# A change to a kernel

A Trainium2 kernel in raw Bass. Each change is traced through the code before it is run; then its result is given, and at the end why.

## The inputs

The reference program's inputs, by name, type and shape:

~~~text
x: float32 [16, 112, 256]
ctx_1024: float32 [16, 375, 256]
L0_xattn_Wq: float32 [256, 256]
L0_xattn_bq: float32 [256]
L0_xattn_Wk: float32 [256, 256]
L0_xattn_bk: float32 [256]
L0_xattn_Wv: float32 [256, 256]
L0_xattn_bv: float32 [256]
L0_xattn_Wo: float32 [256, 256]
L0_xattn_bo: float32 [256]
L0_ffn_classifier_weight: float32 [40, 256]
L0_ffn_e_score_correction_bias: float32 [40]
L0_ffn_gate_up_proj: float32 [40, 256, 256]
L0_ffn_down_proj: float32 [32, 256, 128]
L1_xattn_Wq: float32 [256, 256]
L1_xattn_bq: float32 [256]
L1_xattn_Wk: float32 [256, 256]
L1_xattn_bk: float32 [256]
L1_xattn_Wv: float32 [256, 256]
L1_xattn_bv: float32 [256]
L1_xattn_Wp: float32 [256, 256]
L1_xattn_bp: float32 [256]
L1_ffn_w_gate: float32 [704, 256]
L1_ffn_w_up: float32 [704, 256]
L1_ffn_w_down: float32 [256, 704]
~~~

## The kernel

This version passes the check below. Parts that the changes do not touch are left out, as marked.

~~~python
import numpy as np
import concourse.bass as bass
from concourse import mybir
from contextlib import ExitStack
F32 = mybir.dt.float32
F16 = mybir.dt.float16
U32 = mybir.dt.uint32
ALU = mybir.AluOpType
ACT = mybir.ActivationFunctionType
AX_X = mybir.AxisListType.X
B, S, D = 16, 112, 256
M = 375
KC = 125
NJ = M // KC
H, HD = 16, 16
C2 = D // 128
PAIRS = H // 2
GT, GI = 4, 4
ER, EZ, TOPK, EI = 32, 8, 6, 128
ET = ER + EZ
ESCALE = 2.5
CH = 8
CB = B // CH
CT = CB * S
FI = 704
FCH = [128] * 5 + [64]
NR = 4
# ... lines 28 to 34 stand in the diff
PRED = 1.0 - 2.0 ** -22
MAGIC = 1.5 * 2.0 ** 22
TURNS = [(w, [(a, c, 128 * (a - a0)) for a in range(a0, a1)]) for w in (0, 1) for c in range(C2) for a0, a1 in ((0, 4), (4, 6))]
TURNS += [(2, [(a, c, 256 * (c - c0) + 128 * a) for c in range(c0, c1) for a in (0, 1)])
          for c0, c1 in ((0, 2), (2, 4), (4, 5), (5, 6))]
def wait_from(eng, sem, value):
    if not isinstance(value, int) or value > 0:
        eng.wait_ge(sem, value)
class Chain:
    def __init__(self, eng, sem):
        self.eng, self.sem, self.base, self.i, self.per, self.k = eng, sem, 0, None, 0, 0
    def enter(self, i, per):
        self.i, self.per, self.k = i, per, 0
    def leave(self, trips):
        assert self.k == self.per, f"{self.k} links in a pass, not {self.per}"
        self.base += trips * self.per
        self.i, self.k = None, 0
    def link(self, ins):
        ins.then_inc(self.sem, 1)
        self.k += 1
        if self.i is None:
            self.base += 1
            self.k = 0
            self.eng.wait_ge(self.sem, self.base)
        else:
            self.eng.wait_ge(self.sem, self.i * self.per + (self.base + self.k))
class Tally:
# ... lines 62 to 66 left out
    def step(self, n=1):
        self.eng.reg_add(self.reg, self.reg, n)
def build(nc, x, ctxT, attn, wc, ebias, powers, wgu, wdn, fg, fu, fd, out):
    ctx = ExitStack()
    with ctx:
        def sb(name, shape, dt=F32):
            return ctx.enter_context(nc.sbuf_tensor(name, shape, dt))
        def sem(name):
            return ctx.enter_context(nc.semaphore(name))
        kscr = nc.dram_tensor("kscr", (B, 2, D, M), F16, kind="Internal").ap()
        qscr = nc.dram_tensor("qscr", (B, 2, D, S), F16, kind="Internal").ap()
        X = sb("X", [S, B * D])
# ... lines 79 to 97 left out
        Kp = sb("Kp", [128, NR * PAIRS * M], F16)
        Qz = sb("Qz", [128, NR * PAIRS * 2 * S], F16)
        Vx = [sb(f"Vx{p}", [128, NJ, H, 32]) for p in (0, 1)]
        Prs = sb("Pr", [128, 2, NJ, H, S])
        Pr = [Prs[:, p] for p in (0, 1)]
        ext = sb("ext", [128, H])
        mm16 = sb("mm16", [128, 2 * H], F16)
        mT = sb("mT", [128, S], F16)
        Ot = sb("Ot", [128, GT, S])
        den = sb("den", [128, H])
        Oq = sb("Oq", [128, D])
        On = sb("On", [128, C2, S])
        xT2 = sb("xT2", [128, C2, B * S])
        wc_sb = sb("wc_sb", [128, C2, ET])
        eb_sb = sb("eb_sb", [128, ET])
        W = sb("W", [128, B * ET])
        r8 = sb("r8", [128, B * 8])
        top, rsum, above, zw, zb = (sb(n, [128, B]) for n in ("top", "rsum", "above", "zw", "zb"))
        wgu_sb = [sb(f"wgu{p}", [128, C2, 2 * EI]) for p in range(NE)]
        wdn_sb = [sb(f"wdn{p}", [128, D]) for p in range(NE)]
        pow_sb = sb("pow_sb", [1, ER // 2])
        onecol = sb("onecol", [128, 1])
        used = sb("used", [128, ER])
        used1 = sb("used1", [1, ER])
        words = sb("words", [1, 2])
# ... lines 123 to 129 stand in the diff
        spare = Pr[0][:, :, :, :].rearrange("r j h q -> r (j h q)")
        probs, biased, gt, eq, cu, c2 = (spare[0:S, B * ET * n:B * ET * (n + 1)].rearrange("q (b e) -> q b e", e=ET)
                                         for n in range(6))
        spare1 = Pr[1][:, :, :, :].rearrange("r j h q -> r (j h q)")
        hfirst, hrest = ([spare1[:, CT * (2 * n + p):CT * (2 * n + p + 1)] for p in (0, 1)] for n in (0, 1))
        sg, hf, qh = (spare1[:, FI * n:FI * (n + 1)] for n in range(3))
        xq = spare1[:, 3 * FI:3 * FI + D]
        xqT = spare1[:, 3 * FI + D:3 * FI + D + C2 * S].rearrange("p (c q) -> p c q", c=C2)
        hT = spare1[:, 3 * FI + D + C2 * S:3 * FI + D + (C2 + 6) * S].rearrange("p (c q) -> p c q", c=6)
        kfull = [spare1[:, CH * CT + C2 * M * n:CH * CT + C2 * M * (n + 1)].rearrange("p (c m) -> p c m", c=C2)
                 for n in (0, 1)]
        at = 3 * FI + D + (C2 + 6) * S
        qrh, qch = (spare1[:, at + FI * n:at + FI * (n + 1)] for n in range(2))
        at += 2 * FI
# ... lines 144 to 150 stand in the diff
        first_weights_loaded = sem("first_weights_loaded")
        x_loaded = sem("x_loaded")
        weights_loaded = sem("weights_loaded")
        ident_ready = sem("ident_ready")
        constants_set = sem("constants_set")
        dve_link = sem("dve_link")
        bias_added = sem("bias_added")
        stats_ready = sem("stats_ready")
        padding_set = sem("padding_set")
        experts_done = sem("experts_done")
        ctx_loaded = [sem(f"ctx_loaded{p}") for p in (0, 1)]
        x_normalised = sem("x_normalised")
        x_is_turned = sem("x_is_turned")
        xT_copied = sem("xT_copied")
        keys_projected = sem("keys_projected")
        queries_projected = sem("queries_projected")
        keys_high_ready = sem("keys_high_ready")
        keys_low_ready = sem("keys_low_ready")
        queries_high_ready = sem("queries_high_ready")
        queries_low_ready = sem("queries_low_ready")
        split_stored = [sem(f"split_stored{p}") for p in (0, 1)]
        kq_loaded = [sem(f"kq_loaded{r}") for r in range(NR)]
        values_ctx_loaded = [sem(f"values_ctx_loaded{p}") for p in (0, 1)]
# ... lines 174 to 189 left out
        values_normalised = sem("values_normalised")
        values_are_turned = sem("values_are_turned")
        router_x_normalised = sem("router_x_normalised")
        router_x_turned = sem("router_x_turned")
        router_xT_copied = sem("router_xT_copied")
        logits_ready = sem("logits_ready")
        logits_shifted = sem("logits_shifted")
        tokens_routed = sem("tokens_routed")
        experts_xT_copied = sem("experts_xT_copied")
        router_exps_ready = sem("router_exps_ready")
        gate_up_weights_loaded = [sem(f"gate_up_weights_loaded{p}") for p in range(NE)]
        down_weights_loaded = [sem(f"down_weights_loaded{p}") for p in range(NE)]
        used_by_token = sem("used_by_token")
        used_by_chunks = sem("used_by_chunks")
        mask_ready = sem("mask_ready")
        first_gate_up_ready = sem("first_gate_up_ready")
        first_silu_ready = sem("first_silu_ready")
        first_gated = sem("first_gated")
        first_down_ready = sem("first_down_ready")
        first_added = sem("first_added")
        rest_gate_up_ready = sem("rest_gate_up_ready")
        rest_silu_ready = sem("rest_silu_ready")
        rest_gated = sem("rest_gated")
# ... lines 213 to 218 stand in the diff
        h_gated = sem("h_gated")
        xq_ready = sem("xq_ready")
        xq_is_turned = sem("xq_is_turned")
        xqT_copied = sem("xqT_copied")
        x_scales_ready = sem("x_scales_ready")
        x_divided = sem("x_divided")
        x_rounded = sem("x_rounded")
        h_scales_ready = sem("h_scales_ready")
        h_divided = sem("h_divided")
        h_rounded = sem("h_rounded")
        ffn_gate_ready = sem("ffn_gate_ready")
        ffn_up_ready = sem("ffn_up_ready")
        ffn_silu_ready = sem("ffn_silu_ready")
        hq_ready = sem("hq_ready")
        hq_is_turned = sem("hq_is_turned")
        hqT_copied = sem("hqT_copied")
        ffn_down_ready = sem("ffn_down_ready")
        ffn_added = sem("ffn_added")
        out_stored = sem("out_stored")
        silu_table_loaded = sem("silu_table_loaded")
        block = ctx.enter_context(nc.Block())
        NW0, NW = 16 * 3, 16 * (4 + 7 + 3)
        def kslot(s):
# ... lines 242 to 249 left out
        def _(sp):
            for par in (0, 1):
                sp.sem_inc(split_stored[par], 16)
            def load_ctx(b, par):
                sp.dma_start(ctx_sb[par][:, :, :],
                             ctxT[bass.ds(b, 1)].rearrange("b (c p) m -> p (b c) m", p=128)).then_inc(ctx_loaded[par], 16)
# ... lines 256 to 276 left out
            for n, w in enumerate((fg, fu)):
                sp.dma_start(fq[:, 6 * D * n:6 * D * n + 5 * D].rearrange("p (t d) -> p t d", d=D),
                             w[0:640, :].rearrange("(t p) d -> p t d", p=128)).then_inc(ffn_weights_loaded, 16)
                sp.dma_start(fq[0:64, 6 * D * n + 5 * D:6 * D * (n + 1)], w[640:704, :]).then_inc(ffn_weights_loaded, 16)
            sp.dma_start(fq[:, 12 * D:12 * D + 2 * FI].rearrange("p (t d) -> p t d", d=FI),
                         fd.rearrange("(t p) d -> p t d", p=128)).then_inc(ffn_weights_loaded, 16)
            def store_keys(b, n, par):
                for ready in (keys_high_ready, keys_low_ready):
                    sp.wait_ge(ready, n)
                sp.dma_start(kscr[bass.ds(b, 1)].rearrange("b s (c p) m -> p (b s c) m", p=128),
                             ksp[par][:, :, :, :].rearrange("p s c m -> p (s c) m")).then_inc(split_stored[par], 16)
            def store_queries(b, n, par):
                for ready in (queries_high_ready, queries_low_ready):
                    sp.wait_ge(ready, n)
                sp.dma_start(qscr[bass.ds(b, 1)].rearrange("b s (c p) m -> p (b s c) m", p=128),
                             qsp[par][:, :, :, :].rearrange("p s c m -> p (s c) m")).then_inc(split_stored[par], 16)
            for l in (0, 1):
# ... lines 294 to 296 left out
                def load_kq(b):
                    k0, q0 = b % NR * PAIRS * M, b % NR * PAIRS * 2 * S
                    for s in range(3):
                        kd = kscr[b, kslot(s)].rearrange("(p r) m -> r p m", r=32)
                        sp.dma_start(Kp[32 * s:32 * s + 32, k0:k0 + PAIRS * M].rearrange(
                            "r (p m) -> r p m", p=PAIRS), kd).then_inc(kq_loaded[b % NR], 16)
                        for a in (0, 1):
                            qd = qscr[b, qslot(s)].rearrange("(p a r) m -> a r p m", a=2, r=HD)[a]
                            r0 = 32 * s + HD * a
                            sp.dma_start(Qz[r0:r0 + HD, q0:q0 + PAIRS * 2 * S].rearrange(
                                "r (p a q) -> r p a q", p=PAIRS, a=2)[:, :, a, :], qd).then_inc(kq_loaded[b % NR], 16)
                def flatten(b):
                    sp.wait_ge(maxima_copied, B * l + b + 1)
                    q0 = b % NR * PAIRS * 2 * S
                    for part in (0, 1):
                        sp.dma_start(Qz[96 + part:97 + part, q0:q0 + PAIRS * 2 * S].rearrange("o (h q) -> o h q", q=S),
# ... lines 313 to 381 left out
            with sp.Fori(0, B) as i:
                sp.wait_ge(ffn_added, i + 1)
                sp.dma_start(out[bass.ds(i, 1)].rearrange("b q d -> q (b d)"), X[:, bass.ds(i * D, D)]).then_inc(out_stored, 16)
            sp.wait_ge(out_stored, 16 * B)
        @block.gpsimd
        def _(pool):
            nc.gpsimd.memset(onecol[:, :], 1.0).then_inc(constants_set, 1)
            nc.gpsimd.memset(warm[:, :], 0.0).then_inc(constants_set, 1)
            nc.gpsimd.memset(ident[:, :], 0.0).then_inc(ident_ready, 1)
            nc.gpsimd.memset(ident16[:, :], 0.0).then_inc(ident_ready, 1)
            pool.wait_ge(ident_ready, 2)
            for m in (ident, ident16):
                nc.gpsimd.affine_select(out=m[:, :], in_=m[:, :], compare_op=ALU.not_equal, fill=1.0, base=0,
                                        pattern=[[-1, 128]], channel_multiplier=1).then_inc(ident_ready, 1)
            for p in (0, 1):
                nc.gpsimd.memset(Vx[p][:, :, :, :], 1.0).then_inc(padding_set, 1)
            nc.gpsimd.memset(Qz[:, :], 0.0).then_inc(padding_set, 1)
            pool.wait_ge(padding_set, 3)
            nc.gpsimd.memset(Kp[96:128, :], 1.0).then_inc(padding_set, 1)
            pool.wait_ge(padding_set, 4)
            nc.gpsimd.memset(fq[64:128, 5 * D:6 * D], 0.0).then_inc(padding_set, 1)
            nc.gpsimd.memset(fq[64:128, 11 * D:12 * D], 0.0).then_inc(padding_set, 1)
            pool.wait_ge(padding_set, 6)
            nc.gpsimd.memset(fq[:, 12 * D + 2 * FI:18 * D], 0.0).then_inc(padding_set, 1)
            def add_bias(l):
                pool.wait_ge(x_normalised, B * l + B)
                with pool.Fori(0, B) as i:
                    xb = X[:, bass.ds(i * D, D)]
# ... lines 410 to 415 stand in the diff
                    nc.gpsimd.tensor_tensor(ksp[par][:, 1, :, :], kfull[par], ksp[par][:, 0, :, :],
                                            ALU.subtract).then_inc(keys_low_ready, 1)
            add_bias(1)
            G = nc.gpsimd
            def over(dst, src, factor, nb, done):
                blk = lambda t: t[0:S, 0:16 * nb].rearrange("p (b e) -> p b e", e=16)
                G.tensor_tensor(blk(dst), blk(src), factor[0:S, :].rearrange("p (b o) -> p b o", o=1).broadcast_to(
                    [S, nb, 16]), ALU.mult).then_inc(done, 1)
            def x_over(i):
                pool.wait_ge(x_scales_ready, i + 1)
                wait_from(pool, xq_ready, i)
                over(qrx, xn[0], rcx, NX, x_divided)
            def x_back(i, par):
                pool.wait_ge(x_rounded, i + 1)
                wait_from(pool, xq_is_turned, i)
                over(xq, qrx, scx[par], NX, xq_ready)
            def h_over(i):
                pool.wait_ge(h_scales_ready, i + 1)
                wait_from(pool, hq_ready, i)
                over(qrh, hf, rch, NH, h_divided)
            def h_back(i, par):
                pool.wait_ge(h_rounded, i + 1)
                wait_from(pool, hq_is_turned, i)
# ... lines 439 to 459 left out
        def _(pe):
# ... lines 461 to 474 left out
            for l in (0, 1):
                g0 = B * l
# ... lines 477 to 497 left out
                turn_x(g0, 0)
                turn_x(g0 + 1, 1)
                project_queries(g0, 0)
                with pe.Fori(0, B // 2 - 1) as i:
                    for k in (1, 2):
                        g = i * 2 + (g0 + k)
# ... lines 504 to 509 left out
                project_queries(g0 + B - 1, 1)
# ... lines 511 to 514 left out
                pe.wait_ge(queries_low_ready, g0 + B + 1)
                pe.wait_ge(keys_low_ready, g0 + B + 1)
                pe.wait_ge(keys_high_ready, g0 + B + 1)
                pe.wait_ge(queries_high_ready, g0 + B + 1)
                def score_rows(g, p):
                    if g * PAIRS + p >= 2:
                        pe.wait_ge(row_maximum_taken, g * PAIRS + p - 1)
                    if p == 1 and g > 0:
                        pe.wait_ge(maxima_copied, g)
                    k0, q0 = (g % NR * PAIRS + p) * M, (g % NR * PAIRS + p) * 2 * S
# ... lines 525 to 528 left out
                def score_cols(g, k):
# ... lines 530 to 534 left out
                    for u in (0, 1):
                        p = 2 * t + u
                        k0, q0 = (g % NR * PAIRS + p) * M + j * KC, (g % NR * PAIRS + p) * 2 * S
# ... lines 538 to 574 left out
                def project_values(g, j, c):
                    if j == 0 and c == 0:
                        pe.wait_ge(values_ctx_loaded[g % 2], 16 * (B // 2 * l + (g - g0) // 2 + 1))
# ... lines 578 to 593 left out
                for b in range(-1, B):
                    g = g0 + b
                    if 0 <= b < B - 1:
                        keys_here(b + 1)
                    rows, cols, sums = iter(range(PAIRS)), iter(range(NJ * GT)), iter(range(GT))
                    values = iter([(j, c) for j in range(NJ) for c in range(C2)])
                    for step in (PE_FIRST if b < 0 else PE_ORDER).split():
                        if step == "R" and b < B - 1:
                            score_rows(g + 1, next(rows))
                        elif step in ("V", "W") and b < B - 1:
                            project_values(g + 1, *next(values))
                            if step == "W":
                                values_begun = g + 2
                        elif step == "M" and b < B - 1:
                            turn_maxima(g + 1)
                        elif step == "C":
                            score_cols(g, next(cols))
                        elif step == "A":
                            sum_values(g, next(sums))
                        elif step == "S" and b > 0:
                            turn_sums(g - 1)
                        elif step == "T" and b > 0:
                            turn_values(g - 1)
                        elif step == "O" and b > 0:
                            project_out(g - 1)
                            outs_begun = g
                turn_sums(g0 + B - 1)
                turn_values(g0 + B - 1)
                project_out(g0 + B - 1)
                outs_begun = g0 + B
                if l == 0:
# ... lines 625 to 638 left out
                    def logits(b, par):
                        pe.wait_ge(router_xT_copied, b + 1)
                        for c in range(C2):
                            last = mm(psf[0:S, bass.ds(b * LGW + LG0, ET)], xT[par][:, c, :], wc_sb[:, c, :],
# ... lines 643 to 667 left out
                    def gate_up(e, c, bank, done):
                        for half_ in (0, 1):
                            for q in range(C2):
                                last = mm(ps[:, bank, half_ * CT:(half_ + 1) * CT],
                                          wgu_sb[e % NE][:, q, EI * half_:EI * half_ + EI],
                                          xT2[:, q, c * CT:(c + 1) * CT], start=(q == 0), stop=(q == C2 - 1))
# ... lines 674 to 688 left out
                        if e >= 2:
                            pe.wait_ge(first_added, e - 1)
                        down(e, hfirst[e % 2], 4 + e % 2, first_down_ready)
                    def rest_gate_up(e, c):
                        gate_up(e, c, 2 + c % 2, rest_gate_up_ready)
                    def rest_down(e, c):
                        rest_n.step()
                        n = rest_n.now()
                        pe.wait_ge(rest_gated, n)
                        pe.wait_ge(rest_added, n)
                        down(e, hrest[c % 2], 6 + c % 2, rest_down_ready)
                    first_gate_up(0)
                    pe.wait_ge(keys_high_ready, 2 * B + 1)
                    for e in range(ER):
                        with pe.If(in_rest(e)):
                            for c in range(1, CH):
                                rest_gate_up(e, c)
                                if c == 1:
                                    first_down(e)
                                else:
                                    rest_down(e, c - 1)
                            first_gate_up(e + 1)
                            rest_down(e, CH - 1)
# ... lines 712 to 718 stand in the diff
                for a, c, col in pieces:
                    if w < 2:
                        src, r, n = fq[0:FCH[a], (6 * w + a) * D + 128 * c:(6 * w + a) * D + 128 * c + 128], 128, FCH[a]
                    else:
                        at = 12 * D + a * FI + 128 * c
                        src, r, n = fq[:, at:at + FCH[c]], FCH[c], 128
                    last = nc.tensor.transpose(ps[0:r, k % 2, col:col + n], src, ident[0:n, 0:n])
                last.then_inc(weights_turned, 1)
            pe.wait_ge(weights_copied, len(TURNS))
            def turn_xq(i):
                pe.wait_ge(xq_ready, i + 1)
                for c in range(C2):
                    last = nc.tensor.transpose(ps[:, 4, c * S:(c + 1) * S], xq[0:S, 128 * c:128 * c + 128], ident[0:S, 0:S])
                last.then_inc(xq_is_turned, 1)
            def gate_or_up(w, bank, done):
                for half_ in (0, 1):
                    for c in range(C2):
                        last = mm(ps[0:S, bank + half_, 0:FI // 2], xqT[:, c, :],
                                  w[:, c, half_ * (FI // 2):(half_ + 1) * (FI // 2)],
                                  start=(c == 0), stop=(c == C2 - 1))
                last.then_inc(done, 1)
            def turn_h(i):
                pe.wait_ge(hq_ready, i + 1)
# ... lines 742 to 777 left out
        def _(act):
# ... lines 779 to 790 left out
            for l in (0, 1):
                g0 = B * l
# ... lines 793 to 809 left out
                x_turned(g0, 0)
                x_turned(g0 + 1, 1)
                queries_high(g0, 0, 0)
                with act.Fori(0, B // 2 - 1) as i:
                    for k in (1, 2):
                        g = i * 2 + (g0 + k)
# ... lines 816 to 821 left out
                queries_high(g0 + B - 1, B // 2 - 1, 1)
# ... lines 823 to 838 left out
                    A(Vx[g % 2][0:KC, 2, :, 0:HD], ps[0:KC, 7, 0:D].rearrange("r (h d) -> r h d", d=HD),
                      ACT.Copy).then_inc(values_copied, 1)
                def values_turned(g):
                    act.wait_ge(values_are_turned, g + 1)
                    for c in range(C2):
                        last = A(On[:, c, :], ps[:, 7, D + S * c:D + S * (c + 1)], ACT.Identity, bias=bv_sb[l][:, c:c + 1])
                    last.then_inc(values_biased, 1)
                def sums_out(g):
                    act.wait_ge(values_summed, g + 1)
                    A(Ot[:, :, :].rearrange("r t q -> r (t q)"), ps[:, 6, 0:GT * S], ACT.Copy).then_inc(sums_copied, 1)
                values_out(g0)
                last_values_out(g0)
                for b in range(B):
                    g, units = g0 + b, iter(range(NJ * GT))
                    for step in ACT_ORDER.split():
                        if step == "exp":
                            exps(g, next(units))
                        elif step == "values" and b < B - 1:
                            values_out(g + 1)
                        elif step == "last" and b < B - 1:
                            last_values_out(g + 1)
                        elif step == "turned" and b > 0:
                            values_turned(g - 1)
                        elif step == "sums":
# ... lines 863 to 868 stand in the diff
                        for par in (0, 1):
                            n = i * 2 + (par + 1)
                            act.wait_ge(router_x_turned, n + 2)
                            act.wait_ge(logits_ready, n)
                            A(xT[par][:, :, :].rearrange("p c q -> p (c q)"), ps[:, par, 0:C2 * S], ACT.Copy).then_inc(router_xT_copied, 1)
                            for c in range(C2):
                                last = A(xT2[:, c, bass.ds((i * 2 + par) * S, S)], ps[:, par, c * S:(c + 1) * S], ACT.Copy)
                            last.then_inc(experts_xT_copied, 1)
                    act.wait_ge(logits_shifted, 1)
                    A(probs, probs, ACT.Exp).then_inc(router_exps_ready, 1)
                    with act.Fori(0, 5) as i:
                        for par in (0, 1):
                            keys_high(1, i * 2 + (B + par + 2), i + 1, par)
                    in_rest = load_mask(act)
                    with act.Fori(0, 2) as i:
                        for par in (0, 1):
                            keys_high(1, i * 2 + (B + par + 12), i + 6, par)
                    rest_n = Tally(act, "act_rest")
                    A(warm[:, :], warm[:, :], ACT.Silu).then_inc(silu_table_loaded, 1)
                    act.wait_ge(silu_table_loaded, 1)
                    def first_silu(e):
                        if e < ER:
                            act.wait_ge(first_gate_up_ready, e + 1)
                            A(hfirst[e % 2], ps[:, e % 2, 0:CT], ACT.Silu).then_inc(first_silu_ready, 1)
                    def rest_silu(c):
                        rest_n.step()
# ... lines 895 to 902 left out
            for k, (w, pieces) in enumerate(TURNS):
                act.wait_ge(weights_turned, k + 1)
                a, c, _ = pieces[0]
                if w < 2:
                    n = sum(FCH[a] for a, _, _ in pieces)
                    A((fgT, fuT)[w][:, c, 128 * a:128 * a + n], ps[:, k % 2, 0:n], ACT.Copy).then_inc(weights_copied, 1)
                else:
                    n, r = len(pieces) // 2, FCH[c]
# ... lines 911 to 935 left out
        @block.vector
        def _(dve):
            V = nc.vector
            ch = Chain(dve, dve_link)
            def hold():
                V.memset(junk[:, :], 0.0)
            def norms(have_stats):
                if not have_stats:
                    for b in range(B):
                        last = V.bn_stats(stats[0:S, 6 * b:6 * b + 6], X[:, b * D:(b + 1) * D])
                    ch.link(last)
                for b in range(B):
                    last = V.bn_aggr(mv[0:S, 2 * b:2 * b + 2], stats[0:S, 6 * b:6 * b + 6])
                ch.link(last)
                mva = mv[0:S, :].rearrange("p (b e) -> p b e", e=2)
                ch.link(V.tensor_scalar(var[0:S, :], mva[:, :, 1], EPS, None, ALU.add))
                ch.link(V.tensor_scalar(nt[0:S, :].bitcast(U32), var[0:S, :].bitcast(U32), 1, None, ALU.logical_shift_right))
                ch.link(V.tensor_scalar(rstd[0:S, :].bitcast(U32), nt[0:S, :].bitcast(U32), -1.0, float(0x5F3759DF),
                                        ALU.mult, ALU.add))
                for _ in range(3):
                    ch.link(V.scalar_tensor_tensor(nt[0:S, :], rstd[0:S, :], -0.5, rstd[0:S, :], ALU.mult, ALU.mult))
                    ch.link(V.tensor_tensor(nt[0:S, :], nt[0:S, :], var[0:S, :], ALU.mult))
                    ch.link(V.scalar_tensor_tensor(rstd[0:S, :], nt[0:S, :], 1.5, rstd[0:S, :], ALU.add, ALU.mult))
# ... lines 959 to 982 stand in the diff
                                           ALU.bitwise_and)
                if k == 1:
                    return V.tensor_scalar(c[0:p, 0:n], c[0:p, 0:n], 1.0, MAGIC, ALU.max, ALU.mult)
                if k == 2:
                    return V.scalar_tensor_tensor(r[0:p, 0:n], r[0:p, 0:n], PRED, c[0:p, 0:n], ALU.mult, ALU.add)
                return V.tensor_tensor(r[0:p, 0:n], r[0:p, 0:n], c[0:p, 0:n], ALU.subtract)
            dve.wait_ge(x_loaded, 16)
            for l in (0, 1):
                g0 = B * l
                norms(False)
                def split_low(g, par):
                    if l == 0:
                        dve.wait_ge(keys_high_ready, g + 2)
                        for m in range(C2):
                            last = V.scalar_tensor_tensor(ksp[par][:, 1, m, :], ps[:, 2 * par + m, 0:M],
                                                          bqk[l][:, 2 + m:3 + m], ksp[par][:, 0, m, :],
                                                          ALU.add, ALU.subtract)
                        last.then_inc(keys_low_ready, 1)
                    dve.wait_ge(queries_high_ready, g + 2)
                    for m in range(C2):
                        last = V.scalar_tensor_tensor(qsp[par][:, 1, m, :], ps[:, 4 + par, m * S:(m + 1) * S],
                                                      bqk[l][:, m:m + 1], qsp[par][:, 0, m, :], ALU.add, ALU.subtract)
                    last.then_inc(queries_low_ready, 1)
                for b in (0, 1):
                    layer_norm(b, xn[b]).then_inc(x_normalised, 1)
                dve.wait_ge(x_is_turned, g0 + 2)
# ... lines 1009 to 1011 left out
                with dve.Fori(0, B // 2 - 2) as i:
                    for par in (0, 1):
                        g = i * 2 + (g0 + par)
# ... lines 1015 to 1017 left out
                dve.wait_ge(x_is_turned, g0 + B - 1)
                layer_norm(B - 1, xn[1]).then_inc(x_normalised, 1)
                for b in range(B - 4, B):
                    split_low(g0 + b, b % 2)
# ... lines 1022 to 1024 left out
                def row_maximum(g, p):
                    dve.wait_ge(row_scores_ready, g * PAIRS + p + 1)
                    V.tensor_reduce(ext[0:S, 2 * p:2 * p + 2], ps[0:S, 2 * (p % 2):2 * (p % 2) + 2, 0:M],
                                    AX_X, red).then_inc(row_maximum_taken, 1)
                def split_maxima(g):
                    dve.wait_ge(row_maximum_taken, (g + 1) * PAIRS)
                    ch.link(V.tensor_scalar(mm16[0:S, 0:H], ext[0:S, :], -1.0, None, ALU.mult))
                    V.scalar_tensor_tensor(mm16[0:S, H:2 * H], ext[0:S, :], -1.0, mm16[0:S, 0:H],
                                           ALU.mult, ALU.subtract).then_inc(maxima_split, 1)
                def copy_maxima(g):
                    dve.wait_ge(maxima_turned, g + 1)
                    if g > 0:
                        dve.wait_ge(maxima_flattened, 32 * g)
                    V.tensor_copy(mT[0:2 * H, :], ps[0:2 * H, 3, 400:400 + S // 2].bitcast(F16)).then_inc(maxima_copied, 1)
                def normalise(g):
                    dve.wait_ge(sums_turned, g + 1)
                    sums = ps[0:S, 6, :].rearrange("q (h e) -> q h e", e=32)
                    ch.link(V.reciprocal(den[0:S, :], sums[:, :, HD]))
                    V.tensor_tensor(Oq[0:S, :].rearrange("q (h d) -> q h d", d=HD), sums[:, :, 0:HD],
                                    den[0:S, :].rearrange("q (h o) -> q h o", o=1).broadcast_to([S, H, HD]),
                                    ALU.mult).then_inc(values_normalised, 1)
                def residual(g, b):
                    dve.wait_ge(bias_added, g + 1)
                    dve.wait_ge(out_projected, g + 1)
                    xb = X[:, b * D:(b + 1) * D]
# ... lines 1050 to 1056 stand in the diff
                    row_maximum(g0, p)
# ... lines 1058 to 1064 stand in the diff
                        elif step == "split" and b < B - 1:
                            split_maxima(g + 1)
                        elif step == "copy" and b < B - 1:
                            copy_maxima(g + 1)
                        elif step == "normalise" and b > 0:
# ... lines 1070 to 1079 stand in the diff
                if l == 0:
                    norms(True)
                    with dve.Fori(0, B // 2) as i:
                        for par in (0, 1):
                            dve.wait_ge(router_x_turned, i * 2 + (par + 1))
                            layer_norm(i * 2 + par, xn[par]).then_inc(router_x_normalised, 1)
                    dve.wait_ge(logits_ready, B + 2)
                    spread = lambda t: t.rearrange("q (b o) -> q b o", o=1).broadcast_to([S, B, ET])
                    lg = psf[0:S, LG0:LG0 + B * LGW].rearrange("q (b e) -> q b e", e=LGW)[:, :, 0:ET]
                    ch.link(V.tensor_reduce(top[0:S, :], lg, AX_X, ALU.max))
                    V.tensor_tensor(probs, lg, spread(top[0:S, :]), ALU.subtract).then_inc(logits_shifted, 1)
                    dve.wait_ge(router_exps_ready, 1)
                    ch.link(V.tensor_reduce(rsum[0:S, :], probs, AX_X, ALU.add))
                    ch.link(V.reciprocal(rsum[0:S, :], rsum[0:S, :]))
                    ch.link(V.tensor_tensor(probs, probs, spread(rsum[0:S, :]), ALU.mult))
                    ch.link(V.tensor_tensor(biased, probs, eb_sb[0:S, :].rearrange("q (o e) -> q o e", o=1).broadcast_to(
                        [S, B, ET]), ALU.add))
                    for b in range(B):
                        last = V.max(r8[0:S, 8 * b:8 * b + 8], biased[:, b, :])
                    ch.link(last)
                    least = r8[0:S, :].rearrange("q (b k) -> q b k", k=8)[:, :, TOPK - 1:TOPK].broadcast_to([S, B, ET])
                    ch.link(V.tensor_tensor(gt, biased, least, ALU.is_gt))
                    V.tensor_reduce(above[0:S, :], gt, AX_X, ALU.add)
                    ch.link(V.tensor_tensor(eq, biased, least, ALU.is_equal))
                    src, step = eq, 1
                    while step < ET:
                        dst = (cu, c2)[(step.bit_length() - 1) % 2]
                        V.tensor_copy(dst[:, :, 0:step], src[:, :, 0:step])
                        ch.link(V.tensor_tensor(dst[:, :, step:ET], src[:, :, step:ET], src[:, :, 0:ET - step], ALU.add))
                        src, step = dst, 2 * step
                    dst = c2 if src is cu else cu
                    ch.link(V.tensor_tensor(dst, src, spread(above[0:S, :]), ALU.add))
                    ch.link(V.scalar_tensor_tensor(eq, dst, float(TOPK), eq, ALU.is_le, ALU.mult))
                    ch.link(V.tensor_tensor(gt, gt, eq, ALU.add))
                    w3 = W[0:S, :].rearrange("q (b e) -> q b e", e=ET)
                    V.scalar_tensor_tensor(w3, probs, ESCALE, gt, ALU.mult, ALU.mult).then_inc(tokens_routed, 1)
                    dve.wait_ge(tokens_routed, 1)
                    ch.link(V.tensor_reduce(used[0:S, :], W[0:S, CB * ET:].rearrange("q (b e) -> q e b", e=ET)[:, 0:ER, :],
                                            AX_X, ALU.max))
                    V.tensor_scalar(used[0:S, :], used[0:S, :], 0.0, None, ALU.is_gt).then_inc(used_by_token, 1)
                    dve.wait_ge(used_by_chunks, 1)
                    ch.link(V.tensor_scalar(used1[:, :], ps[0:1, 2, 0:ER], 0.0, None, ALU.is_gt))
                    u3 = used1[:, :].rearrange("o (k i) -> o k i", i=ER // 2)
                    ch.link(V.tensor_tensor(u3, u3, pow_sb[:, :].rearrange("o (k i) -> o k i", k=1).broadcast_to(
                        [1, 2, ER // 2]), ALU.mult))
                    ch.link(V.tensor_reduce(words[:, :], u3, AX_X, ALU.add))
                    ch.link(V.tensor_copy(iw[:, :], words[:, :]))
                    ch.link(V.tensor_scalar(iw[:, 1:2], iw[:, 1:2], ER // 2, None, ALU.logical_shift_left))
# ... lines 1128 to 1130 left out
                    def gate(h, bank, done):
                        V.tensor_tensor(h, h, ps[:, bank, CT:2 * CT], ALU.mult).then_inc(done, 1)
                    def add(e, c, bank, done):
                        for v in range(CB):
                            b = CB * c + v
                            xb = X[:, b * D:(b + 1) * D]
                            last = V.scalar_tensor_tensor(xb, ps[0:S, bank, v * D:(v + 1) * D],
                                                          W[0:S, e + b * ET:e + b * ET + 1], xb, ALU.mult, ALU.add)
# ... lines 1139 to 1143 left out
                    def first_add(e):
# ... lines 1145 to 1147 left out
                        add(e, 0, 4 + e % 2, first_added)
                    def rest_gate(c):
                        rest_gates.step()
                        dve.wait_ge(rest_silu_ready, rest_gates.now())
                        gate(hrest[c % 2], 2 + c % 2, rest_gated)
                    def rest_add(e, c):
                        rest_adds.step()
                        dve.wait_ge(rest_down_ready, rest_adds.now())
                        add(e, c, 6 + c % 2, rest_added)
                    w0 = W[0:S, :].rearrange("q (b e) -> q b e", e=ET)[:, :, ER:ET]
                    ch.link(V.tensor_reduce(zw[0:S, :], w0, AX_X, ALU.add))
                    ch.link(V.tensor_tensor(zw[0:S, :], zw[0:S, :], rstd[0:S, :], ALU.mult))
                    V.scalar_tensor_tensor(zb[0:S, :], zw[0:S, :], -1.0, mv[0:S, :].rearrange(
                        "p (b e) -> p b e", e=2)[:, :, 0], ALU.mult, ALU.mult)
                    ch.link(V.tensor_scalar(zw[0:S, :], zw[0:S, :], 1.0, None, ALU.add))
                    for b in range(B):
                        xb = X[:, b * D:(b + 1) * D]
                        last = V.tensor_scalar(xb, xb, zw[0:S, b:b + 1], zb[0:S, b:b + 1], ALU.mult, ALU.add)
                    ch.link(last)
# ... lines 1167 to 1183 left out
            def scales(p, src, am, sc, rc, nb):
                ch.link(V.tensor_reduce(am[0:p, :], src[0:p, 0:16 * nb].rearrange("p (b e) -> p b e", e=16),
                                        AX_X, ALU.max, apply_absolute_value=True))
                ch.link(V.tensor_scalar(sc[0:p, :], am[0:p, :], 1.0 / 6.0, 1e-12, ALU.mult, ALU.max))
                return V.reciprocal(rc[0:p, :], sc[0:p, :])
            def to_fp4(p, r, c, n):
                for k in range(3):
                    ch.link(fp4_step(p, r, c, n, k))
                return fp4_step(p, r, c, n, 3)
            def x_scales(i, par):
                ch.link(layer_norm(i, xn[0]))
# ... lines 1195 to 1198 left out
            def gate_h(i, par):
                dve.wait_ge(ffn_silu_ready, i + 1)
                dve.wait_ge(ffn_up_ready, i + 1)
                V.tensor_tensor(hf[0:S, :].rearrange("p (a b) -> p a b", a=2),
                                sg[0:S, :].rearrange("p (a b) -> p a b", a=2), ps[0:S, 2:4, 0:FI // 2],
                                ALU.mult).then_inc(h_gated, 1)
# ... lines 1205 to 1217 left out
            def ffn_sum(i):
                dve.wait_ge(ffn_down_ready, i + 1)
                xb = X[:, bass.ds(i * D, D)]
                V.tensor_tensor(xb, xb, ps[0:S, 7, 0:D], ALU.add).then_inc(ffn_added, 1)
# ... lines 1222 to 1229 left out
            with dve.Fori(0, (B - 4) // 2) as i:
                ch.enter(i, 2 * (2 + 3 + 3 + 3))
                ffn_batch(i * 2 + 1, 1)
                ffn_batch(i * 2 + 2, 0)
            ch.leave((B - 4) // 2)
# ... lines 1235 to 1266 left out
~~~

## The check

Each version is built for the chip and then run in the instruction-level simulator with its race detector on. The run must end, and the outputs must be finite and agree with the reference within bounds. A version can fail by a data race, a semaphore race, a deadlock, NaN or inf, wrong values, a read of memory that it has not written, or a refusal by the build. The simulator fills memory that was never written with NaN and refuses most reads of bytes that still belong to an earlier tile.

## Change 1, to the kernel above

~~~diff
--- before.py
+++ after.py
@@ -28,7 +28,7 @@
 NE = 4
 PE_FIRST = "R R V V R V V R W R W R R R M"
 PE_ORDER = "R R V C C V R C V C R V C R S C R C W C W R C R C T A A C C M O A A"
-DVE_ORDER = "max max max max max max normalise max max split copy residual"
+DVE_ORDER = "max q max q max q max max max normalise max max split copy residual"
 ACT_ORDER = "exp exp exp exp values exp exp exp exp last exp exp turned exp exp sums"
 NW16 = 3 * 6 * D // 16 // B
 EPS = 1e-5
@@ -123,7 +123,8 @@
         iw = sb("iw", [1, 2], U32)
         mask = sb("mask", [1, 1], U32)
         fq = sb("fq", [128, 3 * 6 * D])
-        amw, scw, rcw = (sb(n, [128, NW16]) for n in ("amw", "scw", "rcw"))
+        amw = sb("amw", [128, NW16])
+        scw, rcw = ([sb(f"{n}{p}", [128, NW16]) for p in (0, 1)] for n in ("scw", "rcw"))
         NX, NH = D // 16, FI // 16
         amx, amh, rcx, rch = (sb(n, [128, k]) for n, k in (("amx", NX), ("amh", NH), ("rcx", NX), ("rch", NH)))
         scx, sch = ([sb(f"{n}{p}", [128, k]) for p in (0, 1)] for n, k in (("scx", NX), ("sch", NH)))
@@ -144,7 +145,7 @@
         qrx, qcx = (spare1[:, at + D * n:at + D * (n + 1)] for n in range(2))
         fgT, fuT = (spare[:, C2 * FI * n:C2 * FI * (n + 1)].rearrange("p (c o) -> p c o", c=C2) for n in (0, 1))
         fdT = spare[:, 2 * C2 * FI:2 * C2 * FI + 6 * D].rearrange("p (c o) -> p c o", c=6)
-        qrw, qcw = (xT2[:, n, 0:16 * NW16] for n in (0, 1))
+        qrw, qcw, qtw = (xT2[:, 0, 16 * NW16 * n:16 * NW16 * (n + 1)] for n in range(3))
         ps = ctx.enter_context(nc.psum_tensor("ps", [128, 8, 512], F32))
         psf = ps[:, :, :].rearrange("p k n -> p (k n)")
         LG0, LGW = 2 * 512, 64
@@ -213,6 +214,8 @@
         rest_down_ready = sem("rest_down_ready")
         rest_added = sem("rest_added")
         ffn_weights_loaded = sem("ffn_weights_loaded")
+        weight_scales_ready = sem("weight_scales_ready")
+        pool_link = sem("pool_link")
         weights_quantised = sem("weights_quantised")
         weights_turned = sem("weights_turned")
         weights_copied = sem("weights_copied")
@@ -410,6 +413,28 @@
                     nc.gpsimd.tensor_tensor(xb, xb, bo_sb[l][0:S, :], ALU.add).then_inc(bias_added, 1)
             pool.wait_ge(weights_loaded, NW)
             add_bias(0)
+            def quantise_weights(b):
+                w0 = fq[:, 16 * NW16 * b:16 * NW16 * (b + 1)]
+                blocks = lambda t: t.rearrange("p (b e) -> p b e", e=16)
+                spread = lambda t: t[:, :].rearrange("p (b o) -> p b o", o=1).broadcast_to([128, NW16, 16])
+                P = nc.gpsimd
+                pool.wait_ge(weight_scales_ready, b + 1)
+                P.tensor_tensor(blocks(qrw), blocks(w0), spread(rcw[b % 2]), ALU.mult).then_inc(pool_link, 1)
+                pool.wait_ge(pool_link, 6 * b + 1)
+                P.tensor_tensor(qcw, qrw, qrw, ALU.mult).then_inc(pool_link, 1)
+                pool.wait_ge(pool_link, 6 * b + 2)
+                P.tensor_scalar(qtw, qcw, 4.0, MAGIC, ALU.is_ge, ALU.mult)
+                P.tensor_scalar(qcw, qcw, 16.0, 2.0 * MAGIC, ALU.is_ge, ALU.mult).then_inc(pool_link, 1)
+                pool.wait_ge(pool_link, 6 * b + 3)
+                P.scalar_tensor_tensor(qcw, qcw, MAGIC, qtw, ALU.add, ALU.add).then_inc(pool_link, 1)
+                pool.wait_ge(pool_link, 6 * b + 4)
+                P.scalar_tensor_tensor(qrw, qrw, PRED, qcw, ALU.mult, ALU.add).then_inc(pool_link, 1)
+                pool.wait_ge(pool_link, 6 * b + 5)
+                P.tensor_tensor(qrw, qrw, qcw, ALU.subtract).then_inc(pool_link, 1)
+                pool.wait_ge(pool_link, 6 * b + 6)
+                P.tensor_tensor(blocks(w0), blocks(qrw), spread(scw[b % 2]), ALU.mult).then_inc(weights_quantised, 1)
+            for b in range(B):
+                quantise_weights(b)
             with pool.Fori(0, B // 2) as i:
                 for par in (0, 1):
                     pool.wait_ge(keys_high_ready, i * 2 + (B + par + 2))
@@ -712,7 +737,7 @@
                         with pe.Else():
                             first_gate_up(e + 1)
                             first_down(e)
-            pe.wait_ge(weights_quantised, 9 * B)
+            pe.wait_ge(weights_quantised, B)
             for k, (w, pieces) in enumerate(TURNS):
                 if k >= 2:
                     pe.wait_ge(weights_copied, k - 1)
@@ -863,6 +888,7 @@
                             sums_out(g)
                 values_turned(g0 + B - 1)
                 if l == 0:
+                    act.wait_ge(weights_quantised, B)
                     for par in (0, 1):
                         keys_high(1, B + par, 0, par)
                     with act.Fori(0, B // 2) as i:
@@ -959,24 +985,17 @@
             def layer_norm(b, dst):
                 return V.tensor_scalar(dst[0:S, :], X[:, bass.ds(b * D, D)], mv[0:S, bass.ds(b * 2, 1)],
                                        rstd[0:S, bass.ds(b, 1)], ALU.subtract, ALU.mult)
-            def quantise_weights(b, k):
-                n, w0 = 16 * NW16, fq[:, bass.ds(b * (16 * NW16), 16 * NW16)]
-                blk = lambda t: t.rearrange("p (b e) -> p b e", e=16)
-                spread = lambda t: t[:, :].rearrange("p (b o) -> p b o", o=1).broadcast_to([128, NW16, 16])
-                wait_from(dve, weights_quantised, b * 9 + k)
+            def scale_weights(b, k):
+                w0 = fq[:, 16 * NW16 * b:16 * NW16 * (b + 1)]
                 if k == 0:
-                    last = V.tensor_reduce(amw[:, :], blk(w0), AX_X, ALU.max, apply_absolute_value=True)
+                    ch.link(V.tensor_reduce(amw[:, :], w0.rearrange("p (b e) -> p b e", e=16), AX_X, ALU.max,
+                                            apply_absolute_value=True))
                 elif k == 1:
-                    last = V.tensor_scalar(scw[:, :], amw[:, :], 1.0 / 6.0, 1e-12, ALU.mult, ALU.max)
-                elif k == 2:
-                    last = V.reciprocal(rcw[:, :], scw[:, :])
-                elif k == 3:
-                    last = V.tensor_tensor(blk(qrw), blk(w0), spread(rcw), ALU.mult)
-                elif k < 8:
-                    last = fp4_step(128, qrw, qcw, n, k - 4)
+                    if b >= 2:
+                        dve.wait_ge(weights_quantised, b - 1)
+                    ch.link(V.tensor_scalar(scw[b % 2][:, :], amw[:, :], 1.0 / 6.0, 1e-12, ALU.mult, ALU.max))
                 else:
-                    last = V.tensor_tensor(blk(w0), blk(qrw), spread(scw), ALU.mult)
-                last.then_inc(weights_quantised, 1)
+                    V.reciprocal(rcw[b % 2][:, :], scw[b % 2][:, :]).then_inc(weight_scales_ready, 1)
             def fp4_step(p, r, c, n, k):
                 if k == 0:
                     return V.tensor_scalar(c[0:p, 0:n].bitcast(U32), r[0:p, 0:n].bitcast(U32), 0x7F800000, None,
@@ -1050,7 +1069,7 @@
                     V.tensor_tensor(xb, xb, ps[0:S, 7, 0:D], ALU.add).then_inc(residual_added, 1)
                     dve.wait_ge(residual_added, g + 1)
                     V.bn_stats(stats[0:S, b * 6:b * 6 + 6], xb).then_inc(stats_ready, 1)
-                if l == 1:
+                if l == 0:
                     dve.wait_ge(ffn_weights_loaded, 16 * 5)
                     dve.wait_ge(padding_set, 7)
                 for p in range(PAIRS):
@@ -1058,7 +1077,7 @@
                 split_maxima(g0)
                 copy_maxima(g0)
                 for b in range(B):
-                    g, pairs, pieces = g0 + b, iter(range(PAIRS)), iter(range(9))
+                    g, pairs, steps = g0 + b, iter(range(PAIRS)), iter(range(3))
                     for step in DVE_ORDER.split():
                         if step == "max" and b < B - 1:
                             row_maximum(g + 1, next(pairs))
@@ -1070,10 +1089,8 @@
                             normalise(g - 1)
                         elif step == "residual" and b > 0:
                             residual(g - 1, b - 1)
-                        if l == 1 and step == "max":
-                            quantise_weights(b, next(pieces))
-                    if l == 1:
-                        quantise_weights(b, next(pieces))
+                        elif step == "q" and l == 0:
+                            scale_weights(b, next(steps))
                 normalise(g0 + B - 1)
                 residual(g0 + B - 1, B - 1)
                 dve.wait_ge(stats_ready, g0 + B)
~~~

### Trace

1. The hunks in order.
- `DVE_ORDER` gains three `q` steps.
- `scw` and `rcw` become pairs indexed by `b % 2`; `amw` stays single. `NW16` = 3·6·256/16/16 = 18.
- `qrw`, `qcw` and the new `qtw` are three slices of 288 columns in `xT2[:, 0, 0:864]`.
- New semaphores `weight_scales_ready` and `pool_link`.
- GpSimd gets `quantise_weights(b)` for 16 trips between `add_bias(0)` and the keys-low loop. It reads and writes `fq`, `qrw`, `qcw`, `qtw`, reads `rcw` and `scw`, and increments `weights_quantised` once a trip.
- PE waits for `weights_quantised` at 16 instead of 144.
- ACT waits for `weights_quantised` at 16 before its router part.
- DVE's `quantise_weights` is replaced by `scale_weights(b, k)`, with three steps.
- The DVE waits on `ffn_weights_loaded` and `padding_set` move from layer 1 to layer 0.
- The `q` steps run in layer 0 only.

2. Shapes and first writes. `xT2` is `[128, 2, 1792]`, so columns 0 to 864 fit in chunk 0. The `fq` slice for b = 15 is columns 4320 to 4608, which equals 18·256. `qrw` is first written by the multiply with `rcw`, `qcw` by `qrw * qrw`, and `qtw` by the first `tensor_scalar`, each before its first read. The five loads give 80 = `16 * 5`, and the memsets bring `padding_set` to 7. All GpSimd operands are fp32 in SBUF, none in PSUM. The added space is two buffers of 72 bytes a partition.

3. Can the moved DVE waits block layer 0? The five `fq` loads stand before `for l in (0, 1):` on SP, and the seven memsets stand at the head of the GpSimd stream, waiting only on their own counts. The SP lines 256 to 276 before the loads are left out. On the printed lines both counts are reached without any help from DVE.

4. The scale hand-over, by trips. For each b, DVE runs k = 0, 1, 2, and the first two are linked by `ch.link`. The reciprocal increments `weight_scales_ready` to b + 1, which GpSimd awaits before it reads `rcw[b % 2]`. At b = 0 and 1 DVE does not wait. At b = 2 it waits `weights_quantised >= 1`, the last instruction of GpSimd trip 0, which reads `scw[0]`; the read of `rcw[0]` in that trip finished earlier, by `pool_link >= 1`. At b = 9 the wait is 8, which is trip 7, parity 1. At b = 15 it is 14, trip 13. Both buffers are therefore free when rewritten. `amw` is read at k = 1, and the link there waits for completion before the next k = 0. DVE reads slice b of `fq` while GpSimd writes slices below b, which are disjoint columns.

5. Is there a cycle through `add_bias(0)`? GpSimd needs `x_normalised >= 16` before it. DVE makes those increments before the attention loop, and the first wait on `weights_quantised` comes inside that loop at b = 2. GpSimd trip b needs only DVE's scales for b. ACT's new wait for 16 stands after `values_turned(g0 + B - 1)`, when DVE has passed its `q` steps of b = 15. The keys-low loop follows the quantisation and waits `keys_high_ready >= 18`, which ACT gives after its new wait. No instruction waits on one behind it.

6. `xT2` reuse. ACT writes `xT2[:, c, ...]` in the router loop, after `act.wait_ge(weights_quantised, B)`. The 16th increment comes from the last reader of `qrw`, and all earlier scratch accesses of trip 15 precede it through the `pool_link` waits, apart from the question in step 7. That wait closes the overlap with the router copies.

7. The GpSimd chain inside one trip. There are six increments a trip: values 6b+1 to 6b+6, so 1 to 6 for b = 0 and 91 to 96 for b = 15, each awaited before the next instruction. One instruction carries none:
`P.tensor_scalar(qtw, qcw, 4.0, MAGIC, ALU.is_ge, ALU.mult)`, followed with no wait by
`P.tensor_scalar(qcw, qcw, 16.0, 2.0 * MAGIC, ...)`.
The first reads `qcw` and the second overwrites it; later `scalar_tensor_tensor(qcw, qcw, MAGIC, qtw, ...)` reads `qtw` after a wait on the second only. Is either pair unordered? The Trainium skill, "GPSIMD Engine Reference", warns that consecutive Pool instructions are no barrier between Q7 cores, and that the hazard is a read of partitions that another core wrote. Each core serves its own 16 partitions and starts the next instruction when its share of the previous one is finished. Both instructions cover partitions 0 to 127 elementwise, so each core reads `qcw` before it overwrites it, and completion of the second on all eight cores implies the `qtw` write was issued earlier by every core. The pair is ordered per core. Whether the race detector credits that, the page does not say.

8. Between trips. The last multiply of trip b reads `qrw`, and the first multiply of trip b + 1 writes `qrw` after waiting only on `weight_scales_ready >= b + 2`. That increment follows `weights_quantised >= b`, which is trip b − 1, not trip b. Any order rests again on the per-core sequence of step 7, same partitions on both sides, a write after a read. This is the weakest point among the accesses.

9. Values. The old constant was c = max(2^exponent(|r|), 1)·MAGIC, with |r| ≤ 6, so c is MAGIC, 2·MAGIC or 4·MAGIC. The new one is MAGIC + MAGIC·[r² ≥ 4] + 2·MAGIC·[r² ≥ 16]. For r = 1.3 it gives MAGIC, for r = 3 it gives 2·MAGIC, for r = 5 it gives 4·MAGIC. The sums are exact in fp32. A rounding of r² at the thresholds affects only r next to 2 or 4, which both grids round to 2 or 4. The steps `r * PRED + c` and `- c` are unchanged, so the arithmetic agrees.

10. Legality of the new instructions. In the passing code GpSimd issues `memset`, `affine_select` and `tensor_tensor` with `add`, `subtract` and `mult`, broadcast operand included. The change adds two forms to it: `P.tensor_scalar` with `is_ge` and `mult`, and `P.scalar_tensor_tensor` twice a trip. Every `scalar_tensor_tensor` in the printed kernel is issued as `V.scalar_tensor_tensor`. The Trainium skill, "VectorE: DVE Perf Modes", names it among Vector instructions, while the GPSIMD page lists DMA, `memset`, `tensor_copy`, `tensor_tensor`, `iota` and the partition reduce and gives no fused form with a scalar and two tensors. The passing kernel's own GpSimd helpers `over`, `x_over` and `h_over` leave the fp4 rounding, which needs that form, to DVE through `x_rounded` and `h_rounded`. Whether the build accepts the instruction on GpSimd the Trainium skill does not say; the evidence leans towards an opcode that this engine lacks.

11. Weighing. Counts, buffer hand-overs and values close in steps 2 to 6 and 9. Two risks remain. A refusal of `P.scalar_tensor_tensor` or the comparing `P.tensor_scalar` would be met at build time on every run, before any simulation, so it ranks first although it is inferred and not stated. Second is a reported race on `qcw`, `qtw` or `qrw` from the unwaited GpSimd pairs of steps 7 and 8. The forecast is a refusal by the build.

Verdict before the run: the build refuses it (chance of passing: 27 in 100).

### Result

The version was refused by the build.

~~~text
ValueError: I-911: Engine Pool is invalid for TensorScalarPtr instruction. Must be DVE. A scalar_tensor_tensor runs only on the Vector engine (DVE), and the compiler refuses the program. Use nc.vector.scalar_tensor_tensor
  line 1281, in kernel: build(nc, *args, out)
  line 389, in build: @block.gpsimd
  line 437, in _: quantise_weights(b)
  line 429, in quantise_weights: P.scalar_tensor_tensor(qcw, qcw, MAGIC, qtw, ALU.add, ALU.add).then_inc(pool_link, 1)
~~~

## Trying a fix

Step 10 found it: I-911 rejects `P.scalar_tensor_tensor(qcw, qcw, MAGIC, qtw, ...)` on Pool, and the `PRED` call is the same slip. Repair needs `tensor_scalar` plus `tensor_tensor` for each, kept on GpSimd, with recounted links; waits also close the reuse left open in steps 7 and 8.

~~~diff
--- before.py
+++ after.py
@@ -420,17 +420,23 @@
                 P = nc.gpsimd
                 pool.wait_ge(weight_scales_ready, b + 1)
+                wait_from(pool, weights_quantised, b)
                 P.tensor_tensor(blocks(qrw), blocks(w0), spread(rcw[b % 2]), ALU.mult).then_inc(pool_link, 1)
-                pool.wait_ge(pool_link, 6 * b + 1)
+                pool.wait_ge(pool_link, 9 * b + 1)
                 P.tensor_tensor(qcw, qrw, qrw, ALU.mult).then_inc(pool_link, 1)
-                pool.wait_ge(pool_link, 6 * b + 2)
-                P.tensor_scalar(qtw, qcw, 4.0, MAGIC, ALU.is_ge, ALU.mult)
+                pool.wait_ge(pool_link, 9 * b + 2)
+                P.tensor_scalar(qtw, qcw, 4.0, MAGIC, ALU.is_ge, ALU.mult).then_inc(pool_link, 1)
+                pool.wait_ge(pool_link, 9 * b + 3)
                 P.tensor_scalar(qcw, qcw, 16.0, 2.0 * MAGIC, ALU.is_ge, ALU.mult).then_inc(pool_link, 1)
-                pool.wait_ge(pool_link, 6 * b + 3)
-                P.scalar_tensor_tensor(qcw, qcw, MAGIC, qtw, ALU.add, ALU.add).then_inc(pool_link, 1)
-                pool.wait_ge(pool_link, 6 * b + 4)
-                P.scalar_tensor_tensor(qrw, qrw, PRED, qcw, ALU.mult, ALU.add).then_inc(pool_link, 1)
-                pool.wait_ge(pool_link, 6 * b + 5)
+                pool.wait_ge(pool_link, 9 * b + 4)
+                P.tensor_scalar(qcw, qcw, MAGIC, None, ALU.add).then_inc(pool_link, 1)
+                pool.wait_ge(pool_link, 9 * b + 5)
+                P.tensor_tensor(qcw, qcw, qtw, ALU.add).then_inc(pool_link, 1)
+                pool.wait_ge(pool_link, 9 * b + 6)
+                P.tensor_scalar(qrw, qrw, PRED, None, ALU.mult).then_inc(pool_link, 1)
+                pool.wait_ge(pool_link, 9 * b + 7)
+                P.tensor_tensor(qrw, qrw, qcw, ALU.add).then_inc(pool_link, 1)
+                pool.wait_ge(pool_link, 9 * b + 8)
                 P.tensor_tensor(qrw, qrw, qcw, ALU.subtract).then_inc(pool_link, 1)
-                pool.wait_ge(pool_link, 6 * b + 6)
+                pool.wait_ge(pool_link, 9 * b + 9)
                 P.tensor_tensor(blocks(w0), blocks(qrw), spread(scw[b % 2]), ALU.mult).then_inc(weights_quantised, 1)
             for b in range(B):
~~~

No `scalar_tensor_tensor` remains on GpSimd. Each trip makes nine `pool_link` increments, 144 in all, and each is awaited. The operations keep their order and fp32 intermediates, so values should agree. No memory is added. The message stopped after both comparing `P.tensor_scalar` calls had been accepted by the builder, but a later refusal of them, or a hidden hazard in the moved weight work, remains possible. A pass is likely. Chance of passing: 81 in 100.

The patched version passed the check.

The run confirms that the build takes the split forms on GpSimd and that counts and values hold; the patched version was not run on a chip. The patch cures the fault and keeps the quantisation on GpSimd. The waits on `qcw` and `qtw` may be more order than needed. "left open in steps 7 and 8" holds for step 7 only as to whether the race detector credits the order: that step concluded "The pair is ordered per core."

## Why change 1 failed

The rule comes from the message: a `scalar_tensor_tensor` runs only on the Vector engine. Before the change these lines were safe because the weights were rounded by `fp4_step` on DVE, where every printed use of the form is a `V.scalar_tensor_tensor`. The refusal comes on the first call, b = 0, before any simulation.

On a chip. The build refuses this version, so no program exists and nothing reaches a chip.

The trace in hindsight. Step 10 decided it, though by inference from usage rather than from a stated rule, and the verdict of a refusal held. The comparing `P.tensor_scalar`, also suspected in steps 10 and 11, stands in the patched version with the same operations and is accepted. For the unwaited pairs of steps 7 and 8 the patched version adds a wait for each. Step 3 rested partly on left-out SP lines, and step 10's remark that the rounding is left to DVE through `x_rounded` and `h_rounded` rested on left-out lines too. The same step says that the fp4 rounding "needs that form", which is false: the patched version does the rounding on GpSimd with `tensor_scalar` and `tensor_tensor` alone and passes.

To carry over. When a chain of Vector instructions is moved to GpSimd, check each instruction form against the new engine before tracing semaphores: `scalar_tensor_tensor` is accepted only on the Vector engine, so it has to stay there or be split, here into `tensor_scalar` and `tensor_tensor` with the link counts redone.
